# A change to a kernel

A Trainium2 kernel in raw Bass for eight cores. Each change is traced through the code before it is run; then its result is given, and at the end why.

## The inputs

The reference program's inputs, by name, type and shape, before any split over the cores:

~~~text
dense_ctx: float32 [512, 16]
ids: int32 [512, 39]
tbl_0: float32 [125000, 16]
tbl_1: float32 [1000, 16]
tbl_2: float32 [125000, 16]
tbl_3: float32 [125000, 16]
tbl_4: float32 [125000, 16]
tbl_5: float32 [125000, 16]
tbl_6: float32 [1250, 16]
tbl_7: float32 [1250, 16]
tbl_8: float32 [12500, 16]
tbl_9: float32 [1250, 16]
tbl_10: float32 [1000, 16]
tbl_11: float32 [12500, 16]
tbl_12: float32 [125000, 16]
tbl_13: float32 [125000, 16]
tbl_14: float32 [1000, 16]
tbl_15: float32 [1250, 16]
tbl_16: float32 [12500, 16]
tbl_17: float32 [1000, 16]
tbl_18: float32 [125000, 16]
tbl_19: float32 [12500, 16]
tbl_20: float32 [125000, 16]
tbl_21: float32 [125000, 16]
tbl_22: float32 [125000, 16]
tbl_23: float32 [125000, 16]
tbl_24: float32 [1000, 16]
tbl_25: float32 [125000, 16]
tbl_26: float32 [1000, 16]
tbl_27: float32 [12500, 16]
tbl_28: float32 [125000, 16]
tbl_29: float32 [12500, 16]
tbl_30: float32 [1250, 16]
tbl_31: float32 [1250, 16]
tbl_32: float32 [1000, 16]
tbl_33: float32 [1250, 16]
tbl_34: float32 [1250, 16]
tbl_35: float32 [12500, 16]
tbl_36: float32 [1250, 16]
tbl_37: float32 [12500, 16]
tbl_38: float32 [1250, 16]
W_top1: float32 [400, 512]
b_top1: float32 [512]
W_top2: float32 [512, 256]
b_top2: float32 [256]
W_top3: float32 [256, 1]
L0_rec_W0: float32 [128, 1521]
L0_rec_b0: float32 [128]
L0_rec_W1: float32 [128, 4992]
L0_rec_b1: float32 [128]
L0_rec_W2: float32 [128, 4992]
L0_rec_b2: float32 [128]
~~~

## The kernel

This version passes the check below. Parts that the changes do not touch are left out, as marked.

~~~python
from contextlib import ExitStack
import numpy as np
import concourse.bass as bass
from concourse import mybir
ALU = mybir.AluOpType
ACT = mybir.ActivationFunctionType
AX_X = mybir.AxisListType.X
F32 = mybir.dt.float32
F32R = mybir.dt.float32r
I32 = mybir.dt.int32
CORES = 8
P = 128
BANK = 512
BATCH, F, D = 512, 39, 16
H = 128
B = BATCH // CORES
TILE_B = P // D
TILES = B // TILE_B
SINGLES = 2
GATHERS = 3
GATHER_F = F // GATHERS
ROWS = TILE_B * GATHER_F
GROUP = P // F
GROUP_ROWS = GROUP * F
GROUPS = (TILES - SINGLES) // GROUP
GROUP_AT = SINGLES * GATHERS
NGATHER = GROUP_AT + GROUPS * TILE_B
UNITS = SINGLES + GROUPS
def unit_of(t):
    return t if t < SINGLES else SINGLES + (t - SINGLES) // GROUP
def tiles_of(u):
    first = u if u < SINGLES else SINGLES + (u - SINGLES) * GROUP
    return first, first + (1 if u < SINGLES else GROUP)
def gathers_of(u):
    first = u * GATHERS if u < SINGLES else GROUP_AT + (u - SINGLES) * TILE_B
    return first, first + (GATHERS if u < SINGLES else TILE_B)
NDELTA = (F + 1) // 2
PAIRS = NDELTA * F
CHUNK_DELTAS = P // F
PAIR_ROWS = CHUNK_DELTAS * F
PAIR_CHUNKS = -(-NDELTA // CHUNK_DELTAS)
PAD_PAIRS = PAIR_CHUNKS * PAIR_ROWS
QUAD_PARTS = [[(0, 2), (2, 4), (4, PAIR_CHUNKS)], [(0, 4), (4, PAIR_CHUNKS)]]
WRAPPED = F + NDELTA - 1
WRAPPED_ROWS = F + PAIR_CHUNKS * CHUNK_DELTAS - 1
JC = BANK // H
CHUNKS = -(-F // JC)
FIELDS = [list(range(c * JC, min(F, c * JC + JC))) for c in range(CHUNKS)]
VBANKS = 5
LAST_G2_BANK = (TILES * CHUNKS - VBANKS) % VBANKS
ACT_CHUNKS = [[1, 3, 5, 7, 9]] + [[1, 4, 6, 8]] * (TILES - 2) + [[0, 2, 4, 6]]
DVE_CHUNKS = [[c for c in range(CHUNKS) if c not in a] for a in ACT_CHUNKS]
NPROD = max(len(a) for a in ACT_CHUNKS)
G2_FIRST = 12
G2_FIELDS = [(0, G2_FIRST), (G2_FIRST, F + 1)]
FE = F + 1
K_TOP = 3
N1, N2 = 512, 256
M1, M2 = N1 // P, N2 // P
WIDE = 96
QUARTER = 32
QUARTERS = P // QUARTER
HALF_B = QUARTER
HALF_T = HALF_B // TILE_B
# ... lines 65 to 67 left out
NCOLS = COL_WT3 + M2
CONST_IDENT, CONST_TILE = 0, P
CONST_BSEL = CONST_TILE + TILE_B
CONST_JSEL = CONST_BSEL + TILE_B
CONST_FOLD = CONST_JSEL + GATHER_F
NCONST = CONST_FOLD + HALF_B
X0_AT = PAIR_CHUNKS * P
SIDE_X1, SIDE_G2 = 0, P
TURN_AT = 3
TURN_OUT_AT = 4
PAIR_PRODUCTS_AT = 2
FORM_AT = {(1, 1): 2, (3, 1): 3}
FIRST_AT = {(1, 3): 2, (1, 9): 3, (2, 4): 4, (3, 4): 5, (4, 4): 6, (5, 4): 7}
PRODUCTS_AT = {(1, 4): 2, (2, 0): 3, (2, 6): 4, (3, 6): 5, (4, 6): 6, (5, 6): 7}
G2_AT = {(2, 1): 0, (3, 1): 1, (4, 1): 2, (4, 9): 3, (5, 9): 4, (6, 9): 5, (7, 7): 6}
Z1_AT = 5
LAYER0_FROM = [5, 6] + [2] * (TILES - 2)
LAYER0_PARTS = [range(0, 3), range(3, 5), range(5, 7)]
SPREAD_IN = {2: 2, 4: 3}
Z3_TILE, Z3_AT = 6, 4
W1_AHEAD = [2] * 4 + [4] * (CHUNKS - 4)
LO_FIRST = 4
B1_AT = 4
WARM = [16, 4, 1, 0]
GATHER_STEPS = [0, 3, 6, TILE_B]
def parts_done(t, n):
    return sum(len(QUAD_PARTS[u]) for u in range(t)) + n
def x0_done(u):
    return 2 * min(u, SINGLES) + max(u - SINGLES, 0) + 1
def dve_chunk(t, c):
    return c in DVE_CHUNKS[t]
def sums_done(t, c):
    before = sum(len(FIELDS[x]) for u in range(t) for x in DVE_CHUNKS[u])
    return before + sum(len(FIELDS[x]) for x in DVE_CHUNKS[t] if x <= c)
def muls_done(t, k):
    before = sum(len(FIELDS[x]) for u in range(t) for x in ACT_CHUNKS[u])
    return before + sum(len(FIELDS[x]) for x in ACT_CHUNKS[t][:k + 1])
def partials_done(t, i):
    return sum(len(ACT_CHUNKS[u]) + 1 for u in range(t)) + i
def build_program():
    return bass.Bass("TRN2", target_bir_lowering=False)
def bass_dlrm(nc, table, index, consts, cols, w0, b1, w1, w2, dense, wt1_h, wt1_d, wt2_h, y):
    ctx = ExitStack()
    with ctx:
        def sb(name, shape, dt=F32):
            return ctx.enter_context(nc.sbuf_tensor(name, shape, dt))
        def sem(name):
            return ctx.enter_context(nc.semaphore(name))
# ... lines 116 to 128 left out
        spread = sb("spread", [P, TILES, TILE_B, FE])
# ... lines 130 to 132 left out
        x0_rows = nc.dram_tensor("x0_rows", (TILES - SINGLES, WRAPPED_ROWS, P), F32, kind="Internal").ap()
# ... lines 134 to 142 left out
        acc = sb("acc", [P, 2, 2 * H])
        prod = sb("prod", [P, 2, NPROD, JC * H])
        partial = sb("partial", [P, 2, JC * H])
        x2 = sb("x2", [P, 2, H])
        g2_flat = sb("g2_flat", [P, F * B + WIDE])
        g2_sb = g2_flat[:, 0:FE * B].rearrange("p (j b) -> p j b", b=B)
# ... lines 149 to 152 left out
        z1 = sb("z1", [P, WIDE])
        z3_parts = sb("z3_parts", [P, 2, H])
        z3 = sb("z3", [P, WIDE])
        dense_sb = sb("dense_sb", [D, WIDE])
        wt1 = sb("wt1", [P, K_TOP, N1])
        wt1_dense = sb("wt1_dense", [D, N1])
        wt2 = sb("wt2", [P, M1, N2])
        h1 = sb("h1", [P, M1, WIDE])
        h2 = sb("h2", [P, M2, WIDE])
        y_row = sb("y_row", [1, B])
        v = ctx.enter_context(nc.psum_tensor("v", [P, VBANKS, BANK], F32))
        quad_ps = ctx.enter_context(nc.psum_tensor("quad_ps", [P, 2 * BANK], F32))
        side = ctx.enter_context(nc.psum_tensor("side", [P, BANK], F32))
        x0_ps = [v[:, VBANKS - 1, 0:F] if u == 1 else quad_ps[:, X0_AT:X0_AT + GROUP_ROWS] for u in range(UNITS)]
        def quad_part_ps(t, a, b):
            if t == 0 and a < QUAD_PARTS[0][0][1]:
                return v[0:PAIR_ROWS, 1, a * P:b * P]
            return quad_ps[0:PAIR_ROWS, a * P:b * P]
        idle_ps = v[:, 0, 0:P]
        pair_first = quad_ps[0:PAIR_ROWS, BANK:BANK + P]
        x1_ps = [side[:, SIDE_X1:SIDE_X1 + P] if t < SINGLES else quad_ps[:, 0:P] for t in range(TILES)]
        g2_ps = [side[:, SIDE_G2:SIDE_G2 + TILE_B * FE]] * (TILES - 1) + [v[:, LAST_G2_BANK, 0:TILE_B * FE]]
        h1_ps = [quad_ps[:, (c // 2) * BANK + (c % 2) * WIDE:][:, 0:WIDE] for c in range(M1)]
        z3_parts_ps = [quad_ps[:, BANK:BANK + H], v[:, (LAST_G2_BANK + 1) % VBANKS, 0:H]]
        z3_ps = [quad_ps[:, BANK + H:BANK + H + HALF_B], side[:, 0:HALF_B]]
        h2_ps = [v[:, (LAST_G2_BANK + 2 + c) % VBANKS, 0:WIDE] for c in range(M2)]
        y_ps = v[0:1, (LAST_G2_BANK + 2 + M2) % VBANKS, 0:WIDE]
        s_index, s_const, s_cols, s_b1, s_w0 = (sem(n) for n in ("s_index", "s_const", "s_cols", "s_b1", "s_w0"))
        s_w1 = [sem(f"s_w1_{c}") for c in range(CHUNKS)]
        s_w2 = sem("s_w2")
        s_top, s_out = sem("s_top"), sem("s_out")
        s_field = [[sem(f"s_field{u}_{n}") for n in range(GATHERS)] for u in range(SINGLES)]
        s_gathered = [sem(f"s_gathered{u}") for u in range(SINGLES, UNITS)]
        s_x0_rows = [sem(f"s_x0_rows{t}") for t in range(SINGLES, TILES)]
        s_pairs = [sem(f"s_pairs{t}") for t in range(SINGLES, TILES)]
# ... lines 188 to 195 left out
        s_x0 = sem("s_x0")
        s_spread = sem("s_spread")
        s_spread_group = sem("s_spread_group")
        s_quad_t = sem("s_quad_t")
        s_quad_ps = sem("s_quad_ps")
        s_quad = sem("s_quad")
# ... lines 202 to 208 left out
        s_sum = sem("s_sum")
        s_mul = sem("s_mul")
        s_partial = sem("s_partial")
        s_x2 = sem("s_x2")
        s_g2_ps = sem("s_g2_ps")
        s_g2 = sem("s_g2")
        s_g2_last = sem("s_g2_last")
# ... lines 216 to 218 left out
        s_h1_ps, s_h2_ps, s_y_ps = sem("s_h1_ps"), sem("s_h2_ps"), sem("s_y_ps")
        s_h1_act, s_h1_dve, s_h2_act, s_h2_dve = (sem(n) for n in ("s_h1_act", "s_h1_dve", "s_h2_act", "s_h2_dve"))
        s_y = sem("s_y")
        def chunk_cols(c):
            return slice(FIELDS[c][0] * H, (FIELDS[c][-1] + 1) * H)
        block = ctx.enter_context(nc.Block())
        @block.sync
        def _(sp):
# ... lines 227 to 230 left out
            for c in range(CHUNKS):
# ... lines 232 to 235 left out
                sp.dma_start(w_raw[:, chunk_cols(c)], w1[:, chunk_cols(c)]).then_inc(s_w1[c], 16)
            def lay_w2(c):
                a, b = FIELDS[c][0] * H, (FIELDS[c + 1][-1] + 1) * H
                sp.dma_start(w2_sb[:, a:b], w2[:, a:b]).then_inc(s_w2, 16)
            def lay_rows(t):
                u = unit_of(t)
                row = (t - tiles_of(u)[0]) * F
                g, h = gathers_of(u)
                sp.wait_ge(s_gathered[u - SINGLES], 16 * TILE_B)
                for at, n in ((0, F), (F, WRAPPED_ROWS - F)):
                    sp.dma_start(x0_rows[t - SINGLES, at:at + n, :].rearrange("j (g d) -> j g d", d=D),
                                 emb[row:row + n, g:h, :]).then_inc(s_x0_rows[t - SINGLES], 16)
            def lay_pairs(t):
                rows = x0_rows[t - SINGLES, :, :]
                sp.wait_ge(s_x0_rows[t - SINGLES], 32)
                if t - 2 >= SINGLES:
                    sp.wait_ge(s_quad_rows, t - 1 - SINGLES)
                else:
                    sp.wait_ge(s_w0_sum, 1)
                for e in range(CHUNK_DELTAS):
                    second = bass.AP(tensor=rows.tensor, offset=rows.offset + e * P,
                                     ap=[[P, F], [CHUNK_DELTAS * P, PAIR_CHUNKS], [1, P]])
                    sp.dma_start(pair_second[e * F:(e + 1) * F, t % 2, :].rearrange("j (c p) -> j c p", p=P),
                                 second).then_inc(s_pairs[t - SINGLES], 16)
            for t in range(SINGLES, TILES):
                first, end = tiles_of(unit_of(t))
                if t == first:
                    lay_rows(t)
                lay_pairs(t)
                if t == first:
                    for other in range(first + 1, end):
                        lay_rows(other)
                if 2 * (t - SINGLES) < CHUNKS:
                    lay_w2(2 * (t - SINGLES))
            sp.wait_ge(s_zeros, 1)
            sp.dma_start(dense_sb[:, 0:B], dense).then_inc(s_top, 16)
            sp.dma_start(wt1_dense[:, :], wt1_d).then_inc(s_top, 16)
            sp.dma_start(wt1[:, :, :], wt1_h).then_inc(s_top, 16)
            sp.dma_start(wt2[:, :, :], wt2_h).then_inc(s_top, 16)
            sp.wait_ge(s_y, 1)
# ... lines 276 to 278 left out
        def _(pool):
            def gather(u, first=0, end=None):
                a, b = gathers_of(u)
                rows = ROWS if u < SINGLES else GROUP_ROWS
                for g in range(a + first, b if end is None else a + end):
                    nc.gpsimd.indirect_dma_start(
                        emb[0:rows, g, :], None, table,
                        bass.IndirectOffsetOnAxis(row_of[0:rows, g:g + 1], 0)).then_inc(
                            s_field[u][g - a] if u < SINGLES else s_gathered[u - SINGLES], 16)
            def spread_x0(t):
                pool.wait_ge(s_x0, x0_done(t))
                pool.wait_ge(s_ready, 1)
                nc.gpsimd.tensor_tensor(
                    spread[:, t, :, 0:F], tile_mask.unsqueeze(2).broadcast_to([P, TILE_B, F]),
                    x0[:, t, 0:F].unsqueeze(1).broadcast_to([P, TILE_B, F]), ALU.mult).then_inc(s_spread, 1)
            def sum_products(t):
                into, last = partial[:, t % 2, :], len(ACT_CHUNKS[t]) - 1
                for k in range(1, last + 1):
# ... lines 297 to 299 left out
                    elif t >= 2:
                        pool.wait_ge(s_x2, t - 1)
                    pool.wait_ge(s_mul, muls_done(t, k))
                    nc.gpsimd.tensor_tensor(into[:, 0:w], prod[:, t % 2, 0, 0:w] if k == 1 else into[:, 0:w],
                                            prod[:, t % 2, k, 0:w], ALU.add).then_inc(s_partial, 1)
                pool.wait_ge(s_partial, partials_done(t, last))
                nc.gpsimd.tensor_tensor(into[:, 0:2 * H], into[:, 0:2 * H], into[:, 2 * H:4 * H],
                                        ALU.add).then_inc(s_partial, 1)
            def finish_x2(t):
                into = partial[:, t % 2, :]
                pool.wait_ge(s_partial, partials_done(t, len(ACT_CHUNKS[t])))
                if t < TILES - 1:
                    pool.wait_ge(s_sum, sums_done(t, CHUNKS))
                    nc.gpsimd.tensor_tensor(into[:, 0:2 * H], into[:, 0:2 * H], acc[:, t % 2, :],
                                            ALU.add).then_inc(s_partial, 1)
                    pool.wait_ge(s_partial, partials_done(t + 1, 0))
                if t >= 2:
                    pool.wait_ge(s_g2_ps, t - 1)
                nc.gpsimd.tensor_tensor(x2[:, t % 2, :], into[:, 0:H], into[:, H:2 * H], ALU.add).then_inc(s_x2, 1)
            for one in (z1, z2, z3, dense_sb):
                nc.gpsimd.memset(one[:, B:WIDE], 0.0)
            for several in (h1, h2):
                ins = nc.gpsimd.memset(several[:, :, B:WIDE], 0.0)
            ins.then_inc(s_zeros, 1)
            pool.wait_ge(s_index, 16)
            nc.gpsimd.tensor_tensor(row_of[:, :], index_raw[:, 0, :], index_raw[:, 1, :], ALU.add).then_inc(s_row_of, 1)
# ... lines 326 to 339 left out
        def _(act):
            def w1_high(c):
                act.wait_ge(s_w1[c], 16)
                nc.scalar.activation(w1_hi[:, chunk_cols(c)], w_raw[:, chunk_cols(c)], ACT.Copy).then_inc(s_w1_hi, 1)
            def copy_x0(u):
                a, b = tiles_of(u)
                formed = x0_ps[u][:, 0:(b - a) * F].rearrange("p (t j) -> p t j", j=F)
                act.wait_ge(s_x0_ps, u + 1)
                nc.scalar.activation(x0[:, a:b, 0:F], formed, ACT.Copy).then_inc(s_x0, 1)
                if u < SINGLES:
                    nc.scalar.activation(x0[:, a:b, F:WRAPPED], formed[:, :, 0:WRAPPED - F], ACT.Copy).then_inc(s_x0, 1)
            def spread_part(u, n):
                a, b = tiles_of(u)
                if n == 0:
                    act.wait_ge(s_ready, 1)
                    act.wait_ge(s_x0, x0_done(u))
                nc.scalar.activation(spread[:, a:b, n, 0:F], x0[:, a:b, 0:F], ACT.Copy,
                                     scale=tile_mask[:, n:n + 1]).then_inc(s_spread_group, 1)
            def copy_quad(t):
                for part, (a, b) in enumerate(QUAD_PARTS[t]):
                    act.wait_ge(s_quad_ps, parts_done(t, part + 1))
                    nc.scalar.activation(quad[:, t % 2, a * P:b * P], quad_part_ps(t, a, b), ACT.Copy).then_inc(s_quad, 1)
            def x1_high(t):
                if t == 0:
                    act.wait_ge(s_cols, 16)
                act.wait_ge(s_x1_ps, t + 1)
                nc.scalar.activation(x1_hi[:, t, :], x1_ps[t], ACT.Identity,
                                     bias=col_sb[:, COL_B0:COL_B0 + 1]).then_inc(s_x1_hi, 1)
            def products(t, c):
                k = ACT_CHUNKS[t].index(c)
                act.wait_ge(s_v, t * CHUNKS + c + 1)
                if t >= 2 and k == 0:
                    act.wait_ge(s_x2, t - 1)
                for x, j in enumerate(FIELDS[c]):
                    nc.scalar.activation(prod[:, t % 2, k, x * H:(x + 1) * H],
                                         v[:, (t * CHUNKS + c) % VBANKS, x * H:(x + 1) * H],
                                         ACT.Copy, scale=x0[:, t, j:j + 1]).then_inc(s_mul, 1)
            def g2_out(t):
                act.wait_ge(s_g2_ps, t + 1)
                nc.scalar.activation(g2_sb[:, :, t * TILE_B:(t + 1) * TILE_B],
                                     g2_ps[t].rearrange("p (b j) -> p j b", b=TILE_B), ACT.Copy).then_inc(s_g2, 1)
            def z3_out(half):
                act.wait_ge(s_z3_parts_ps, half + 1)
                nc.scalar.activation(z3_parts[:, half, :], z3_parts_ps[half], ACT.Copy).then_inc(s_z3_parts, 1)
            def z3_full(half):
                act.wait_ge(s_z3_ps, half + 1)
                nc.scalar.activation(z3[:, half * HALF_B:(half + 1) * HALF_B], z3_ps[half], ACT.Identity,
                                     bias=b2_x16[:, 0:1]).then_inc(s_z3, 1)
            act.wait_ge(s_const, 16)
            nc.scalar.activation(choose[:, :, :, :], ident[0:GROUP_ROWS, 0:GROUP_ROWS].rearrange(
                "r (t j) -> r t j", j=F).unsqueeze(2).broadcast_to([GROUP_ROWS, GROUP, CHUNK_DELTAS, F]),
                ACT.Copy).then_inc(s_choose, 1)
            for c in range(2):
                w1_high(c)
            copy_x0(0)
            w1_high(2)
            copy_quad(0)
            w1_high(3)
            x1_high(0)
            copy_x0(1)
            nc.scalar.mul(b0_x16[:, :], col_sb[:, COL_B0:COL_B0 + 1], float(D)).then_inc(s_scaled, 1)
            nc.scalar.mul(b2_x16[:, :], col_sb[:, COL_B2:COL_B2 + 1], float(D)).then_inc(s_scaled, 1)
            for t in range(TILES):
                for c in range(CHUNKS):
                    if t == 0 and c + LO_FIRST < CHUNKS:
                        w1_high(c + LO_FIRST)
                    if c == TURN_OUT_AT and t + 1 < SINGLES:
# ... lines 407 to 411 left out
                    if c == LAYER0_FROM[t] + len(LAYER0_PARTS) and t + 1 < TILES:
                        x1_high(t + 1)
                    if not dve_chunk(t, c):
                        products(t, c)
                    if (t, c) in G2_AT:
                        g2_out(G2_AT[t, c])
                    if (t, c) == (Z3_TILE + 1, 1):
                        z3_out(0)
                    if (t, c) == (Z3_TILE + 1, 7):
                        z3_full(0)
                    if (t, c) == (TILES - 1, Z1_AT):
                        act.wait_ge(s_z1, TILES)
                        act.wait_ge(s_scaled, 2)
                        nc.scalar.activation(z1[:, 0:B], z1_raw[:, :], ACT.Identity,
                                             bias=b0_x16[:, 0:1]).then_inc(s_z1_full, 1)
            z3_out(1)
# ... lines 428 to 432 left out
            act.wait_ge(s_h2_ps, 1)
            nc.scalar.activation(h2[:, 0, 0:B], h2_ps[0][:, 0:B], ACT.Relu, bias=col_sb[:, COL_BT2:COL_BT2 + 1]).then_inc(s_h2_act, 1)
            act.wait_ge(s_y_ps, 1)
            nc.scalar.activation(y_row[:, :], y_ps[:, 0:B], ACT.Copy).then_inc(s_y, 1)
        @block.vector
        def _(dve):
            def w1_low(c):
                dve.wait_ge(s_w1_hi, c + 1)
                nc.vector.tensor_tensor(w1_lo[:, chunk_cols(c)], w_raw[:, chunk_cols(c)], w1_hi[:, chunk_cols(c)].bitcast(F32),
                                        ALU.subtract).then_inc(s_w1_lo, 1)
            def spread_emb(t):
                if t == 0:
                    dve.wait_ge(s_const, 16)
                for n in range(GATHERS):
                    dve.wait_ge(s_field[t][n], 16)
                    nc.vector.tensor_tensor(
                        emb_spread[:, t, n, :, :],
                        emb[0:ROWS, t * GATHERS + n, :].unsqueeze(1).broadcast_to([ROWS, TILE_B, D]),
                        sample_mask.unsqueeze(2).broadcast_to([ROWS, TILE_B, D]), ALU.mult).then_inc(s_emb_spread, 1)
            def pair_products(t):
                dve.wait_ge(s_x0, x0_done(t) + 1)
                one = x0[:, t, 0:F]
                for part in QUAD_PARTS[t]:
                    a, b = part[0] * CHUNK_DELTAS, min(part[1] * CHUNK_DELTAS, NDELTA)
                    shifted = bass.AP(tensor=one.tensor, offset=one.offset + a, ap=[one.ap[0], [1, b - a], [1, F]])
                    nc.vector.tensor_tensor(
                        quad_t[:, t % 2, a * F:b * F].rearrange("p (e j) -> p e j", j=F),
                        one.unsqueeze(1).broadcast_to([P, b - a, F]), shifted, ALU.mult).then_inc(s_quad_t, 1)
            def row_products(t):
                dve.wait_ge(s_pairs[t - SINGLES], 16 * CHUNK_DELTAS)
                dve.wait_ge(s_first, t - SINGLES + 1)
                dve.wait_ge(s_x1_ps, t - 1)
                nc.vector.tensor_tensor(
                    quad[:, t % 2, :].rearrange("q (c p) -> q c p", p=P),
                    pair_second[:, t % 2, :].rearrange("q (c p) -> q c p", p=P),
                    pair_first.unsqueeze(1).broadcast_to([PAIR_ROWS, PAIR_CHUNKS, P]),
                    ALU.mult).then_inc(s_quad_rows, 1)
            def x1_low(t):
                dve.wait_ge(s_x1_hi, t + 1)
                nc.vector.scalar_tensor_tensor(out=x1_lo[:, t, :], in0=x1_ps[t], scalar=col_sb[:, COL_B0:COL_B0 + 1],
                                               in1=x1_hi[:, t, :].bitcast(F32), op0=ALU.add,
                                               op1=ALU.subtract).then_inc(s_x1_lo, 1)
                nc.vector.tensor_reduce(z1_raw[:, t * TILE_B:(t + 1) * TILE_B],
                                        x1_ps[t].rearrange("p (b d) -> p b d", d=D), AX_X, ALU.add).then_inc(s_z1, 1)
            def sums(t, c):
                done = sums_done(t, c) - len(FIELDS[c])
                k = done - sums_done(t, -1)
                dve.wait_ge(s_v, t * CHUNKS + c + 1)
                if t == 0 and k == 0:
                    dve.wait_ge(s_b1, 16)
                if k == 0 and t >= 2:
                    dve.wait_ge(s_x2, t - 1)
                for x, j in enumerate(FIELDS[c]):
                    into = acc[:, t % 2, (k % 2) * H:(k % 2) * H + H]
                    term = v[:, (t * CHUNKS + c) % VBANKS, x * H:(x + 1) * H]
                    weight = x0[:, t, j:j + 1]
                    if k >= 2:
                        dve.wait_ge(s_sum, done - 1)
                    if k == 1:
                        nc.vector.tensor_scalar(into, term, weight, None, ALU.mult).then_inc(s_sum, 1)
                    else:
                        nc.vector.scalar_tensor_tensor(out=into, in0=term, scalar=weight,
                                                       in1=b1_row[:, :] if k == 0 else into,
                                                       op0=ALU.mult, op1=ALU.add).then_inc(s_sum, 1)
                    k += 1
                    done += 1
            for slot in range(2):
                nc.vector.memset(quad_t[:, slot, PAIRS:PAD_PAIRS], 0.0)
            dve.wait_ge(s_const, 16)
            nc.vector.tensor_copy(spread[:, :, :, F], tile_mask.unsqueeze(1).broadcast_to([P, TILES, TILE_B])).then_inc(s_ready, 1)
            dve.wait_ge(s_w0, 16)
            nc.vector.tensor_tensor(w0_sum[:, :], w0_raw[:, 0, :], w0_raw[:, 1, :], ALU.add).then_inc(s_w0_sum, 1)
            w1_low(0)
            spread_emb(0)
            w1_low(1)
            pair_products(0)
            w1_low(2)
            spread_emb(1)
            w1_low(3)
            x1_low(0)
            for t in range(TILES):
                for c in range(CHUNKS):
                    if t == 0 and c + LO_FIRST < CHUNKS:
                        w1_low(c + LO_FIRST)
                    if c == PAIR_PRODUCTS_AT and t + 1 < SINGLES:
                        pair_products(t + 1)
                    if dve_chunk(t, c):
                        sums(t, c)
                    if c == LAYER0_FROM[t] + len(LAYER0_PARTS) and t + 1 < TILES:
                        x1_low(t + 1)
                    if (t, c) in PRODUCTS_AT:
                        row_products(PRODUCTS_AT[t, c])
            t = TILES - 1
            dve.wait_ge(s_g2_ps, TILES)
            for n, (a, b) in enumerate(G2_FIELDS):
                nc.vector.tensor_copy(g2_sb[:, a:b, t * TILE_B:(t + 1) * TILE_B],
                                      g2_ps[t].rearrange("p (b j) -> p j b", b=TILE_B)[:, a:b, :]).then_inc(s_g2_last, 1)
            dve.wait_ge(s_h1_ps, 2)
            for c in range(M1 // 2, M1):
                nc.vector.tensor_scalar(h1[:, c, 0:B], h1_ps[c][:, 0:B], col_sb[:, COL_BT1 + c:COL_BT1 + c + 1], 0.0,
                                        ALU.add, ALU.max).then_inc(s_h1_dve, 1)
            dve.wait_ge(s_h2_ps, 2)
            nc.vector.tensor_scalar(h2[:, 1, 0:B], h2_ps[1][:, 0:B], col_sb[:, COL_BT2 + 1:COL_BT2 + 2], 0.0,
                                    ALU.add, ALU.max).then_inc(s_h2_dve, 1)
        @block.tensor
        def _(pe):
            def form_x0(u):
                a, b = tiles_of(u)
                if u >= SINGLES:
                    pe.wait_ge(s_quad, parts_done(SINGLES, 0))
                    pe.wait_ge(s_x0, x0_done(u) - 1)
                    if u > SINGLES:
                        pe.wait_ge(s_quad_rows, tiles_of(u)[0] - SINGLES)
                if u < SINGLES:
                    for n in range(GATHERS):
                        pe.wait_ge(s_emb_spread, u * GATHERS + n + 1)
                        ins = nc.tensor.matmul(x0_ps[u][:, n * GATHER_F:(n + 1) * GATHER_F],
                                               emb_spread[:, u, n, :, :].rearrange("r b d -> r (b d)"), field_select,
                                               start=True, stop=True)
                else:
                    g, h = gathers_of(u)
                    pe.wait_ge(s_gathered[u - SINGLES], 16 * TILE_B)
                    ins = nc.tensor.transpose(x0_ps[u], emb[:, g:h, :].rearrange("r g d -> r (g d)"),
                                              ident[0:GROUP_ROWS, 0:GROUP_ROWS])
                ins.then_inc(s_x0_ps, 1)
            def form_first(t):
                u = unit_of(t)
                pe.wait_ge(s_choose, 1)
                pe.wait_ge(s_x0, x0_done(u))
                if t > SINGLES:
                    pe.wait_ge(s_quad_rows, t - SINGLES)
                g, h = gathers_of(u)
                at = t - tiles_of(u)[0]
                nc.tensor.matmul(pair_first, choose[:, at, :, :].rearrange("r e j -> r (e j)"),
                                 emb[:, g:h, :].rearrange("r g d -> r (g d)"), start=True, stop=True).then_inc(s_first, 1)
            def turn_pairs(t):
                if t > 0:
                    pe.wait_ge(s_quad, parts_done(t, 0))
                    pe.wait_ge(s_x0, x0_done(t) + 1)
                for part, (a, b) in enumerate(QUAD_PARTS[t]):
                    pe.wait_ge(s_quad_t, parts_done(t, part + 1))
                    for c in range(a, b):
                        ins = nc.tensor.transpose(quad_part_ps(t, c, c + 1),
                                                  quad_t[:, t % 2, c * PAIR_ROWS:(c + 1) * PAIR_ROWS], ident)
                    ins.then_inc(s_quad_ps, 1)
            def layer0(t, chunks):
                if t == 0:
                    pe.wait_ge(s_w0_sum, 1)
                elif chunks[0] == 0:
                    if t == SINGLES:
                        pe.wait_ge(s_quad, parts_done(SINGLES, 0))
                    else:
                        pe.wait_ge(s_z1, t)
                for c in chunks:
                    if t < SINGLES:
                        pe.wait_ge(s_quad, parts_done(t, [c < b for a, b in QUAD_PARTS[t]].index(True) + 1))
                    else:
                        pe.wait_ge(s_quad_rows, t - SINGLES + 1)
                    ins = nc.tensor.matmul(x1_ps[t], w0_sum[:, c * H:(c + 1) * H], quad[:, t % 2, c * P:(c + 1) * P],
                                           start=(c == 0), stop=(c == PAIR_CHUNKS - 1))
                if chunks[-1] == PAIR_CHUNKS - 1:
                    ins.then_inc(s_x1_ps, 1)
            def layer1(t, c):
                g = t * CHUNKS + c
                if c == 0:
                    pe.wait_ge(s_x1_hi, t + 1)
                if t == 0:
                    pe.wait_ge(s_w1_lo, c + 1)
                if g == VBANKS - 1:
                    pe.wait_ge(s_x0, 4)
                if g >= VBANKS:
                    u, e = divmod(g - VBANKS, CHUNKS)
                    if dve_chunk(u, e):
                        pe.wait_ge(s_sum, sums_done(u, e))
                    else:
                        pe.wait_ge(s_mul, muls_done(u, ACT_CHUNKS[u].index(e)))
                out = v[:, g % VBANKS, 0:len(FIELDS[c]) * H]
                nc.tensor.matmul(out, x1_hi[:, t, :], w1_hi[:, chunk_cols(c)], start=True, stop=False)
                nc.tensor.matmul(out, x1_hi[:, t, :], w1_lo[:, chunk_cols(c)], start=False, stop=False)
                if c == 0:
                    pe.wait_ge(s_x1_lo, t + 1)
                nc.tensor.matmul(out, x1_lo[:, t, :], w1_hi[:, chunk_cols(c)], start=False, stop=True).then_inc(s_v, 1)
            def form_g2(t, terms=()):
                if t < SINGLES:
                    pe.wait_ge(s_spread, t + 1)
                else:
                    pe.wait_ge(s_spread_group, TILE_B * (unit_of(t) - SINGLES + 1))
                if t == 0:
                    pe.wait_ge(s_z1, SINGLES)
                elif t < TILES - 1:
                    pe.wait_ge(s_g2, t)
                over = spread[:, t, :, :].rearrange("p b j -> p (b j)")
                pe.wait_ge(s_x2, t + 1)
                for n, (term, added) in enumerate([(x2[:, t % 2, :], None), *terms]):
                    if added is not None:
                        pe.wait_ge(s_sum, added)
                    ins = nc.tensor.matmul(g2_ps[t], term, over, start=(n == 0), stop=(n == len(terms)))
                ins.then_inc(s_g2_ps, 1)
            def z3_terms(half, fields):
                for j in fields:
                    q = j % QUARTERS
                    ins = nc.tensor.matmul(z3_parts_ps[half][q * QUARTER:(q + 1) * QUARTER, :],
                                           g2_sb[:, j, half * HALF_B:(half + 1) * HALF_B], w2_sb[:, j * H:(j + 1) * H],
                                           start=(j < QUARTERS), stop=(j >= F - QUARTERS))
                if fields[-1] == F - 1:
                    ins.then_inc(s_z3_parts_ps, 1)
            def fold_z3(half):
                pe.wait_ge(s_z3_parts, half + 1)
                nc.tensor.matmul(z3_ps[half], z3_parts[:, half, :], parts_fold, start=True, stop=True).then_inc(s_z3_ps, 1)
            def keep_warm(n):
                for _ in range(n):
                    nc.tensor.matmul(idle_ps, ident, ident, start=True, stop=True)
            pe.wait_ge(s_const, 16)
            keep_warm(WARM[0])
            form_x0(0)
            keep_warm(WARM[1])
            turn_pairs(0)
            keep_warm(WARM[2])
            layer0(0, range(PAIR_CHUNKS))
            form_x0(1)
            keep_warm(WARM[3])
            for t in range(TILES):
                for c in range(CHUNKS):
                    layer1(t, c)
                    if c == TURN_AT and t + 1 < SINGLES:
                        turn_pairs(t + 1)
                    if 0 <= c - LAYER0_FROM[t] < len(LAYER0_PARTS) and t + 1 < TILES:
# ... lines 660 to 662 left out
                    if (t, c) in FIRST_AT:
                        form_first(FIRST_AT[t, c])
                    if (t, c) == (Z3_TILE, Z3_AT):
                        pe.wait_ge(s_w2, 16 * (CHUNKS // 2))
                        pe.wait_ge(s_g2, HALF_T)
                        pe.wait_ge(s_quad_rows, TILES - SINGLES)
                        z3_terms(0, range(F))
                    if (t, c) == (Z3_TILE + 1, 5):
                        fold_z3(0)
                    if (t, c) in G2_AT:
                        form_g2(G2_AT[t, c])
            def add_z2(chunks):
                for c in chunks:
                    nc.tensor.matmul(h1_ps[c], wt1[:, 1, c * P:(c + 1) * P], z2[:, :], start=False, stop=False,
                                     skip_group_check=True)
            pe.wait_ge(s_zeros, 1)
            pe.wait_ge(s_z1_full, 1)
            pe.wait_ge(s_top, 64)
            pe.wait_ge(s_z3, 1)
            for c in range(M1):
                nc.tensor.matmul(h1_ps[c], wt1[:, 0, c * P:(c + 1) * P], z1[:, :], start=(c % 2 == 0), stop=False,
                                 skip_group_check=True)
            for c in range(M1):
                nc.tensor.matmul(h1_ps[c], wt1_dense[:, c * P:(c + 1) * P], dense_sb[:, :], start=False, stop=False,
                                 skip_group_check=True)
            t, added = TILES - 1, sums_done(TILES - 1, CHUNKS)
            halves = [(added - sums_done(t, -1)) % 2, (added - sums_done(t, -1) + 1) % 2]
            pe.wait_ge(s_sum, sums_done(t, VBANKS + LAST_G2_BANK))
            form_g2(t, terms=[(acc[:, t % 2, h * H:(h + 1) * H], added - 1 + n) for n, h in enumerate(halves)])
            pe.wait_ge(s_mul, muls_done(TILES - 1, CHUNKS))
            pe.wait_ge(s_g2, TILES - 1)
            for n, (a, b) in enumerate(G2_FIELDS):
                pe.wait_ge(s_g2_last, n + 1)
                z3_terms(1, range(a, min(b, F)))
            add_z2(range(M1 // 2))
            fold_z3(1)
            add_z2(range(M1 // 2, M1))
            pe.wait_ge(s_z3, 2)
            for c in range(M1):
                ins = nc.tensor.matmul(h1_ps[c], wt1[:, 2, c * P:(c + 1) * P], z3[:, :], start=False, stop=True,
                                       skip_group_check=True)
                if c % 2 == 1:
                    ins.then_inc(s_h1_ps, 1)
            for c in range(M2):
                for k in range(M1):
                    if c == 0 and k < M1 // 2:
                        pe.wait_ge(s_h1_act, k + 1)
                    elif c == 0:
                        pe.wait_ge(s_h1_dve, k - M1 // 2 + 1)
                    ins = nc.tensor.matmul(h2_ps[c], wt2[:, k, c * P:(c + 1) * P], h1[:, k, :], start=(k == 0),
                                           stop=(k == M1 - 1))
                ins.then_inc(s_h2_ps, 1)
            for k in range(M2):
                pe.wait_ge(s_h2_dve if k else s_h2_act, 1)
                ins = nc.tensor.matmul(y_ps, col_sb[:, COL_WT3 + k:COL_WT3 + k + 1], h2[:, k, :], start=(k == 0),
                                       stop=(k == M2 - 1))
            ins.then_inc(s_y_ps, 1)
def constants():
    out = np.zeros((P, NCONST), np.float32)
    out[:, CONST_IDENT:CONST_IDENT + P] = np.eye(P, dtype=np.float32)
    for p in range(P):
        out[p, CONST_TILE + p // D] = 1.0
        out[p, CONST_FOLD + p % HALF_B] = 1.0
    for r in range(ROWS):
        out[r, CONST_BSEL + r // GATHER_F] = 1.0
        out[r, CONST_JSEL + r % GATHER_F] = 1.0
    return out
def gather_layout(fields):
    out = np.zeros((GROUP_ROWS, NGATHER), fields.dtype)
    singles = fields[:SINGLES * TILE_B].reshape(SINGLES, TILE_B, GATHERS, GATHER_F)
    out[:ROWS, :GROUP_AT] = singles.transpose(1, 3, 0, 2).reshape(ROWS, GROUP_AT)
    groups = fields[SINGLES * TILE_B:].reshape(GROUPS, GROUP, TILE_B, F)
    out[:, GROUP_AT:] = groups.transpose(1, 3, 0, 2).reshape(GROUP_ROWS, GROUPS * TILE_B)
    return out
def pair_layout(w):
    rows = np.zeros((PAD_PAIRS, H), np.float32)
    for q in range(PAIRS):
        delta, j = divmod(q, F)
        rows[q] = w[:, j, (j + delta) % F]
    return rows.reshape(PAIR_CHUNKS, PAIR_ROWS, H).transpose(1, 0, 2).reshape(PAIR_ROWS, PAIR_CHUNKS * H)
def columns(a):
    return np.asarray(a).reshape(-1, P).T
def kernel(**inputs):
# ... lines 746 to 748 left out
    def given(name, each):
        each = [np.ascontiguousarray(a) for a in each]
        for c in range(CORES):
            maps[c][f"in_{name}_dram"] = each[c % len(each)]
        return nc.dram_tensor(f"in_{name}_dram", each[0].shape, mybir.dt.from_np(each[0].dtype), kind="ExternalInput").ap()
# ... lines 754 to 768 left out
    wt1 = np.asarray(inputs["W_top1"])
    wt2 = np.asarray(inputs["W_top2"])
    y = nc.dram_tensor("out_y_dram", (1, B), F32, kind="ExternalOutput").ap()
# ... lines 772 to 780 left out
~~~

## The check

Each version is built for the chip and then run in the instruction-level simulator with its race detector on. The run must end, and the outputs must be finite and agree with the reference within bounds. A version can fail by a data race, a semaphore race, a deadlock, NaN or inf, wrong values, a read of memory that it has not written, or a refusal by the build. The simulator fills memory that was never written with NaN and refuses most reads of bytes that still belong to an earlier tile.

## Change 1, to the kernel above

~~~diff
--- before.py
+++ after.py
@@ -47,8 +47,11 @@
 CHUNKS = -(-F // JC)
 FIELDS = [list(range(c * JC, min(F, c * JC + JC))) for c in range(CHUNKS)]
 VBANKS = 5
-LAST_G2_BANK = (TILES * CHUNKS - VBANKS) % VBANKS
-ACT_CHUNKS = [[1, 3, 5, 7, 9]] + [[1, 4, 6, 8]] * (TILES - 2) + [[0, 2, 4, 6]]
+V_AT, SIDE_AT, QUAD_AT = [2, 3, 0, 1, 6], 4, [7, 5]
+LAST_G2_AT, STRIPS = 2, 4
+STRIP_B = TILE_B // STRIPS
+STRIP = P // STRIPS
+ACT_CHUNKS = [[1, 3, 5, 7, 9]] + [[2, 5, 8]] * 2 + [[1, 4, 6, 8]] * 4 + [[0, 2, 4]]
 DVE_CHUNKS = [[c for c in range(CHUNKS) if c not in a] for a in ACT_CHUNKS]
 NPROD = max(len(a) for a in ACT_CHUNKS)
 G2_FIRST = 12
@@ -71,17 +74,19 @@
 CONST_JSEL = CONST_BSEL + TILE_B
 CONST_FOLD = CONST_JSEL + GATHER_F
 NCONST = CONST_FOLD + HALF_B
-X0_AT = PAIR_CHUNKS * P
+X0_AT = (PAIR_CHUNKS - QUAD_PARTS[1][0][1]) * P
 SIDE_X1, SIDE_G2 = 0, P
-TURN_AT = 3
-TURN_OUT_AT = 4
-PAIR_PRODUCTS_AT = 2
-FORM_AT = {(1, 1): 2, (3, 1): 3}
-FIRST_AT = {(1, 3): 2, (1, 9): 3, (2, 4): 4, (3, 4): 5, (4, 4): 6, (5, 4): 7}
-PRODUCTS_AT = {(1, 4): 2, (2, 0): 3, (2, 6): 4, (3, 6): 5, (4, 6): 6, (5, 6): 7}
+SPREAD_EMB_AT = 0
+PAIR_PRODUCTS_AT = 3
+TURN_AT = 4
+TURN_OUT_AT = 5
+FORM_AT = {(0, 1): 1, (1, 1): 2, (3, 2): 3}
+FIRST_AT = {(1, 3): 2, (1, 9): 3, (2, 4): 4, (3, 5): 5, (4, 4): 6, (5, 4): 7}
+PRODUCTS_AT = {(1, 4): 2, (2, 0): 3, (2, 6): 4, (3, 7): 5, (4, 6): 6, (5, 6): 7}
 G2_AT = {(2, 1): 0, (3, 1): 1, (4, 1): 2, (4, 9): 3, (5, 9): 4, (6, 9): 5, (7, 7): 6}
 Z1_AT = 5
-LAYER0_FROM = [5, 6] + [2] * (TILES - 2)
+W2_AT = {4: (0, 2), 5: (4, 6, 8)}
+LAYER0_FROM = [6, 6] + [2] * (TILES - 2)
 LAYER0_PARTS = [range(0, 3), range(3, 5), range(5, 7)]
 SPREAD_IN = {2: 2, 4: 3}
 Z3_TILE, Z3_AT = 6, 4
@@ -89,7 +94,7 @@
 LO_FIRST = 4
 B1_AT = 4
 WARM = [16, 4, 1, 0]
-GATHER_STEPS = [0, 3, 6, TILE_B]
+GATHER_STEPS = [0, 4, TILE_B]
 def parts_done(t, n):
     return sum(len(QUAD_PARTS[u]) for u in range(t)) + n
 def x0_done(u):
@@ -160,23 +165,29 @@
         h1 = sb("h1", [P, M1, WIDE])
         h2 = sb("h2", [P, M2, WIDE])
         y_row = sb("y_row", [1, B])
-        v = ctx.enter_context(nc.psum_tensor("v", [P, VBANKS, BANK], F32))
-        quad_ps = ctx.enter_context(nc.psum_tensor("quad_ps", [P, 2 * BANK], F32))
-        side = ctx.enter_context(nc.psum_tensor("side", [P, BANK], F32))
-        x0_ps = [v[:, VBANKS - 1, 0:F] if u == 1 else quad_ps[:, X0_AT:X0_AT + GROUP_ROWS] for u in range(UNITS)]
+        ps = ctx.enter_context(nc.psum_tensor("ps", [P, 8, BANK], F32))
+        side = ps[:, SIDE_AT, :]
+        quad_ps = [ps[:, at, :] for at in QUAD_AT]
+        def v(g):
+            return ps[:, V_AT[g % VBANKS], :]
+        x0_ps = [quad_ps[1][:, X0_AT:X0_AT + GROUP_ROWS] for u in range(UNITS)]
         def quad_part_ps(t, a, b):
+            half = QUAD_PARTS[1][0][1]
             if t == 0 and a < QUAD_PARTS[0][0][1]:
-                return v[0:PAIR_ROWS, 1, a * P:b * P]
-            return quad_ps[0:PAIR_ROWS, a * P:b * P]
-        idle_ps = v[:, 0, 0:P]
-        pair_first = quad_ps[0:PAIR_ROWS, BANK:BANK + P]
-        x1_ps = [side[:, SIDE_X1:SIDE_X1 + P] if t < SINGLES else quad_ps[:, 0:P] for t in range(TILES)]
-        g2_ps = [side[:, SIDE_G2:SIDE_G2 + TILE_B * FE]] * (TILES - 1) + [v[:, LAST_G2_BANK, 0:TILE_B * FE]]
-        h1_ps = [quad_ps[:, (c // 2) * BANK + (c % 2) * WIDE:][:, 0:WIDE] for c in range(M1)]
-        z3_parts_ps = [quad_ps[:, BANK:BANK + H], v[:, (LAST_G2_BANK + 1) % VBANKS, 0:H]]
-        z3_ps = [quad_ps[:, BANK + H:BANK + H + HALF_B], side[:, 0:HALF_B]]
-        h2_ps = [v[:, (LAST_G2_BANK + 2 + c) % VBANKS, 0:WIDE] for c in range(M2)]
-        y_ps = v[0:1, (LAST_G2_BANK + 2 + M2) % VBANKS, 0:WIDE]
+                return v(1)[0:PAIR_ROWS, a * P:b * P]
+            if a < half:
+                return quad_ps[0][0:PAIR_ROWS, a * P:b * P]
+            return quad_ps[1][0:PAIR_ROWS, (a - half) * P:(b - half) * P]
+        idle_ps = v(0)[:, 0:P]
+        pair_first = quad_ps[1][0:PAIR_ROWS, 0:P]
+        x1_ps = [side[:, SIDE_X1:SIDE_X1 + P] if t < SINGLES else quad_ps[0][:, 0:P] for t in range(TILES)]
+        g2_ps = side[:, SIDE_G2:SIDE_G2 + TILE_B * FE]
+        g2_last_ps = ps[:, LAST_G2_AT:LAST_G2_AT + STRIPS, 0:STRIP_B * FE]
+        h1_ps = [quad_ps[0][:, c * WIDE:(c + 1) * WIDE] for c in range(M1)]
+        z3_parts_ps = [quad_ps[1][:, 0:H], v(2)[:, 0:H]]
+        z3_ps = [quad_ps[1][:, H:H + HALF_B], v(3)[:, 0:HALF_B]]
+        h2_ps = [v(4)[:, 0:WIDE], side[:, 0:WIDE]]
+        y_ps = quad_ps[1][0:1, 0:WIDE]
         s_index, s_const, s_cols, s_b1, s_w0 = (sem(n) for n in ("s_index", "s_const", "s_cols", "s_b1", "s_w0"))
         s_w1 = [sem(f"s_w1_{c}") for c in range(CHUNKS)]
         s_w2 = sem("s_w2")
@@ -265,8 +276,8 @@
                 if t == first:
                     for other in range(first + 1, end):
                         lay_rows(other)
-                if 2 * (t - SINGLES) < CHUNKS:
-                    lay_w2(2 * (t - SINGLES))
+                for c in W2_AT.get(t, ()):
+                    lay_w2(c)
             sp.wait_ge(s_zeros, 1)
             sp.dma_start(dense_sb[:, 0:B], dense).then_inc(s_top, 16)
             sp.dma_start(wt1_dense[:, :], wt1_d).then_inc(s_top, 16)
@@ -372,12 +383,12 @@
                     act.wait_ge(s_x2, t - 1)
                 for x, j in enumerate(FIELDS[c]):
                     nc.scalar.activation(prod[:, t % 2, k, x * H:(x + 1) * H],
-                                         v[:, (t * CHUNKS + c) % VBANKS, x * H:(x + 1) * H],
+                                         v(t * CHUNKS + c)[:, x * H:(x + 1) * H],
                                          ACT.Copy, scale=x0[:, t, j:j + 1]).then_inc(s_mul, 1)
             def g2_out(t):
                 act.wait_ge(s_g2_ps, t + 1)
                 nc.scalar.activation(g2_sb[:, :, t * TILE_B:(t + 1) * TILE_B],
-                                     g2_ps[t].rearrange("p (b j) -> p j b", b=TILE_B), ACT.Copy).then_inc(s_g2, 1)
+                                     g2_ps.rearrange("p (b j) -> p j b", b=TILE_B), ACT.Copy).then_inc(s_g2, 1)
             def z3_out(half):
                 act.wait_ge(s_z3_parts_ps, half + 1)
                 nc.scalar.activation(z3_parts[:, half, :], z3_parts_ps[half], ACT.Copy).then_inc(s_z3_parts, 1)
@@ -396,7 +407,6 @@
             copy_quad(0)
             w1_high(3)
             x1_high(0)
-            copy_x0(1)
             nc.scalar.mul(b0_x16[:, :], col_sb[:, COL_B0:COL_B0 + 1], float(D)).then_inc(s_scaled, 1)
             nc.scalar.mul(b2_x16[:, :], col_sb[:, COL_B2:COL_B2 + 1], float(D)).then_inc(s_scaled, 1)
             for t in range(TILES):
@@ -415,9 +425,9 @@
                         products(t, c)
                     if (t, c) in G2_AT:
                         g2_out(G2_AT[t, c])
-                    if (t, c) == (Z3_TILE + 1, 1):
+                    if (t, c) == (Z3_TILE, 7):
                         z3_out(0)
-                    if (t, c) == (Z3_TILE + 1, 7):
+                    if (t, c) == (Z3_TILE, 9):
                         z3_full(0)
                     if (t, c) == (TILES - 1, Z1_AT):
                         act.wait_ge(s_z1, TILES)
@@ -484,7 +494,7 @@
                     dve.wait_ge(s_x2, t - 1)
                 for x, j in enumerate(FIELDS[c]):
                     into = acc[:, t % 2, (k % 2) * H:(k % 2) * H + H]
-                    term = v[:, (t * CHUNKS + c) % VBANKS, x * H:(x + 1) * H]
+                    term = v(t * CHUNKS + c)[:, x * H:(x + 1) * H]
                     weight = x0[:, t, j:j + 1]
                     if k >= 2:
                         dve.wait_ge(s_sum, done - 1)
@@ -507,13 +517,14 @@
             w1_low(1)
             pair_products(0)
             w1_low(2)
-            spread_emb(1)
             w1_low(3)
             x1_low(0)
             for t in range(TILES):
                 for c in range(CHUNKS):
                     if t == 0 and c + LO_FIRST < CHUNKS:
                         w1_low(c + LO_FIRST)
+                    if c == SPREAD_EMB_AT and t + 1 < SINGLES:
+                        spread_emb(t + 1)
                     if c == PAIR_PRODUCTS_AT and t + 1 < SINGLES:
                         pair_products(t + 1)
                     if dve_chunk(t, c):
@@ -525,8 +536,9 @@
             t = TILES - 1
             dve.wait_ge(s_g2_ps, TILES)
             for n, (a, b) in enumerate(G2_FIELDS):
-                nc.vector.tensor_copy(g2_sb[:, a:b, t * TILE_B:(t + 1) * TILE_B],
-                                      g2_ps[t].rearrange("p (b j) -> p j b", b=TILE_B)[:, a:b, :]).then_inc(s_g2_last, 1)
+                nc.vector.tensor_copy(
+                    g2_sb[:, a:b, t * TILE_B:(t + 1) * TILE_B].rearrange("p j (s b) -> p s j b", b=STRIP_B),
+                    g2_last_ps.rearrange("p s (b j) -> p s j b", b=STRIP_B)[:, :, a:b, :]).then_inc(s_g2_last, 1)
             dve.wait_ge(s_h1_ps, 2)
             for c in range(M1 // 2, M1):
                 nc.vector.tensor_scalar(h1[:, c, 0:B], h1_ps[c][:, 0:B], col_sb[:, COL_BT1 + c:COL_BT1 + c + 1], 0.0,
@@ -543,6 +555,8 @@
                     pe.wait_ge(s_x0, x0_done(u) - 1)
                     if u > SINGLES:
                         pe.wait_ge(s_quad_rows, tiles_of(u)[0] - SINGLES)
+                elif u > 0:
+                    pe.wait_ge(s_quad, parts_done(u, 0))
                 if u < SINGLES:
                     for n in range(GATHERS):
                         pe.wait_ge(s_emb_spread, u * GATHERS + n + 1)
@@ -598,36 +612,39 @@
                     pe.wait_ge(s_x1_hi, t + 1)
                 if t == 0:
                     pe.wait_ge(s_w1_lo, c + 1)
-                if g == VBANKS - 1:
-                    pe.wait_ge(s_x0, 4)
                 if g >= VBANKS:
                     u, e = divmod(g - VBANKS, CHUNKS)
                     if dve_chunk(u, e):
                         pe.wait_ge(s_sum, sums_done(u, e))
                     else:
                         pe.wait_ge(s_mul, muls_done(u, ACT_CHUNKS[u].index(e)))
-                out = v[:, g % VBANKS, 0:len(FIELDS[c]) * H]
+                out = v(g)[:, 0:len(FIELDS[c]) * H]
                 nc.tensor.matmul(out, x1_hi[:, t, :], w1_hi[:, chunk_cols(c)], start=True, stop=False)
                 nc.tensor.matmul(out, x1_hi[:, t, :], w1_lo[:, chunk_cols(c)], start=False, stop=False)
                 if c == 0:
                     pe.wait_ge(s_x1_lo, t + 1)
                 nc.tensor.matmul(out, x1_lo[:, t, :], w1_hi[:, chunk_cols(c)], start=False, stop=True).then_inc(s_v, 1)
-            def form_g2(t, terms=()):
+            def form_g2(t):
                 if t < SINGLES:
                     pe.wait_ge(s_spread, t + 1)
                 else:
                     pe.wait_ge(s_spread_group, TILE_B * (unit_of(t) - SINGLES + 1))
                 if t == 0:
                     pe.wait_ge(s_z1, SINGLES)
-                elif t < TILES - 1:
+                else:
                     pe.wait_ge(s_g2, t)
-                over = spread[:, t, :, :].rearrange("p b j -> p (b j)")
                 pe.wait_ge(s_x2, t + 1)
-                for n, (term, added) in enumerate([(x2[:, t % 2, :], None), *terms]):
-                    if added is not None:
-                        pe.wait_ge(s_sum, added)
-                    ins = nc.tensor.matmul(g2_ps[t], term, over, start=(n == 0), stop=(n == len(terms)))
-                ins.then_inc(s_g2_ps, 1)
+                nc.tensor.matmul(g2_ps, x2[:, t % 2, :], spread[:, t, :, :].rearrange("p b j -> p (b j)"),
+                                 start=True, stop=True).then_inc(s_g2_ps, 1)
+            def last_g2(term, first=False, last=False):
+                t = TILES - 1
+                for n in range(STRIPS):
+                    rows = slice(n * STRIP, (n + 1) * STRIP)
+                    ins = nc.tensor.matmul(
+                        g2_last_ps[:, n, :], term[rows, :],
+                        spread[rows, t, n * STRIP_B:(n + 1) * STRIP_B, :].rearrange("p b j -> p (b j)"),
+                        start=first, stop=last)
+                return ins
             def z3_terms(half, fields):
                 for j in fields:
                     q = j % QUARTERS
@@ -649,7 +666,6 @@
             turn_pairs(0)
             keep_warm(WARM[2])
             layer0(0, range(PAIR_CHUNKS))
-            form_x0(1)
             keep_warm(WARM[3])
             for t in range(TILES):
                 for c in range(CHUNKS):
@@ -667,7 +683,7 @@
                         pe.wait_ge(s_g2, HALF_T)
                         pe.wait_ge(s_quad_rows, TILES - SINGLES)
                         z3_terms(0, range(F))
-                    if (t, c) == (Z3_TILE + 1, 5):
+                    if (t, c) == (Z3_TILE, 8):
                         fold_z3(0)
                     if (t, c) in G2_AT:
                         form_g2(G2_AT[t, c])
@@ -680,16 +696,25 @@
             pe.wait_ge(s_top, 64)
             pe.wait_ge(s_z3, 1)
             for c in range(M1):
-                nc.tensor.matmul(h1_ps[c], wt1[:, 0, c * P:(c + 1) * P], z1[:, :], start=(c % 2 == 0), stop=False,
+                nc.tensor.matmul(h1_ps[c], wt1[:, 0, c * P:(c + 1) * P], z1[:, :], start=(c == 0), stop=False,
                                  skip_group_check=True)
-            for c in range(M1):
-                nc.tensor.matmul(h1_ps[c], wt1_dense[:, c * P:(c + 1) * P], dense_sb[:, :], start=False, stop=False,
-                                 skip_group_check=True)
+            def add_dense(chunks):
+                for c in chunks:
+                    nc.tensor.matmul(h1_ps[c], wt1_dense[:, c * P:(c + 1) * P], dense_sb[:, :], start=False, stop=False,
+                                     skip_group_check=True)
+            add_dense(range(M1 // 2))
             t, added = TILES - 1, sums_done(TILES - 1, CHUNKS)
-            halves = [(added - sums_done(t, -1)) % 2, (added - sums_done(t, -1) + 1) % 2]
-            pe.wait_ge(s_sum, sums_done(t, VBANKS + LAST_G2_BANK))
-            form_g2(t, terms=[(acc[:, t % 2, h * H:(h + 1) * H], added - 1 + n) for n, h in enumerate(halves)])
-            pe.wait_ge(s_mul, muls_done(TILES - 1, CHUNKS))
+            last_half = (added - sums_done(t, -1) - 1) % 2
+            pe.wait_ge(s_spread_group, TILE_B * GROUPS)
+            pe.wait_ge(s_g2, TILES - 1)
+            pe.wait_ge(s_mul, muls_done(t, len(ACT_CHUNKS[t]) - 1))
+            pe.wait_ge(s_sum, added - 1)
+            last_g2(acc[:, t % 2, (1 - last_half) * H:(2 - last_half) * H], first=True)
+            pe.wait_ge(s_x2, TILES)
+            last_g2(x2[:, t % 2, :])
+            pe.wait_ge(s_sum, added)
+            last_g2(acc[:, t % 2, last_half * H:(last_half + 1) * H], last=True).then_inc(s_g2_ps, 1)
+            add_dense(range(M1 // 2, M1))
             pe.wait_ge(s_g2, TILES - 1)
             for n, (a, b) in enumerate(G2_FIELDS):
                 pe.wait_ge(s_g2_last, n + 1)
~~~

### Trace

1. Hunks in order.
- Constants: `V_AT, SIDE_AT, QUAD_AT = [2, 3, 0, 1, 6], 4, [7, 5]`; the `ACT_CHUNKS` lists; `LAST_G2_AT, STRIPS = 2, 4`.
- Schedule: `X0_AT` is 384; `FORM_AT`, `FIRST_AT`, `PRODUCTS_AT`, `TURN_*`, `W2_AT`, `LAYER0_FROM`, `GATHER_STEPS` move.
- PSUM: one `ps` of 8 banks.
- SP: `lay_w2` at t=4 and 5.
- ACT: the `v(...)` form, earlier `z3_out(0)`/`z3_full(0)`, and the early `copy_x0(1)` removed.
- DVE: `spread_emb(1)` moves into the loop; the last G2 copy reads four banks.
- PE: `form_x0(1)` waits on `s_quad`; the `s_x0, 4` wait leaves `layer1`; `last_g2` is new; `add_dense` is split; `h1` starts with `c == 0`.

2. PSUM map. v(0..4) are banks 2, 3, 0, 1, 6; side is 4; quad halves are 7 and 5. All eight banks are distinct. `x0_ps` takes columns 384 to 501 of bank 5, inside 512. Quad parts of t=0 fall in bank 3 (256 columns), bank 7 (256:512) and bank 5 (0:384). Those of t=1 fall in bank 7 (0:512) and bank 5 (0:384). No view crosses a bank except `g2_last_ps`.

3. Removed wait `pe.wait_ge(s_x0, 4)`. It protected `x0_ps[1]` in a v bank. That view is now in bank 5, so v(4) has no such reader. Does `form_x0(1)` collide with quad reads in bank 5? `pe.wait_ge(s_quad, parts_done(u, 0))` is 3 for u=1, so all three copies of tile 0 are finished. `turn_pairs(1)` waits `s_x0` for x0_done(1)+1 = 4, after both copies out of bank 5.

4. Order around (0,1). DVE runs `spread_emb(1)` at c=0 before `sums(0, 0)`; PE forms x0(1) at (0,1), needing `s_emb_spread` 4 to 6. DVE reaches those after `x1_low(0)` and `w1_low(4)`, whose producers precede them. `pair_products(1)` at c=3 follows `sums(0, 2)`, which needs only layer1(0,2). `turn_pairs(1)` at c=4 needs `s_quad_t` 5, and layer1(0,4) needs no freed bank. The uses of `FORM_AT` in ACT and PE are left out and are not guessed at. No cycle shows in the printed lines.

5. Layer 0 timing. Tile 1 chunks run at c=6, 7, 8; `x1_high(1)` and `x1_low(1)` come at c=9. Group 3 forms at (3,2). Its bank 5 writes wait for `s_quad_rows` >= tiles_of(3)[0]-2 = 3, reached by `row_products(4)` at (2,6). `form_first(5)` at (3,5) waits `s_x0` for x0_done(3) = 6. The moved places line up.

6. `ACT_CHUNKS`. Tiles 1 and 2 have [2,5,8], tiles 3 to 6 have [1,4,6,8], tile 7 has [0,2,4]. The counts in `partials_done` are len+1 per tile: k=1..last gives len-1 increments, the fold one, the accumulator add one. This matches for len 3. A few lines of `sum_products` are left out, so its width handling is not judged.

7. `W2_AT`: chunk pairs (0,2) at t=4 and (4,6,8) at t=5 are five DMAs, 80 increments. `pe.wait_ge(s_w2, 16 * (CHUNKS // 2))` is 80. The waiter is at (6,4), and SP at t=5 needs `s_quad_rows` 2, so this closes.

8. Early z3. `z3_terms(0)` at (6,4) writes bank 5 after `s_quad_rows` >= 6, so `pair_first` is dead. `s_g2` 4 comes from `g2_out(3)` at (4,9). ACT reads at (6,7); `fold_z3(0)` at (6,8) waits `s_z3_parts`; `z3_full(0)` is at (6,9). PE reaches (6,8) without needing anything later on ACT.

9. Last G2. Strip n contracts 32 partitions, which hold samples 2n and 2n+1, into bank 2+n; four row tiles write four different banks. The zero mask elsewhere makes the other partitions contribute nothing, so values are kept. Bank 2 last held g=75 (c=5) and bank 3 g=76 (c=6), both DVE chunks, covered by `s_sum` >= added-1. Bank 4: `s_g2` >= 7. Bank 5: `s_z3` >= 1. Each bank gets one start, then two adds. After added-1 sums, the half `1 - last_half` is final; the other waits for `added`.

10. The DVE copy reads [p, s, j, b], three free dims, from PSUM and writes SBUF with the same order and counts (4, fields, 2). The operand has one PSUM input, which VectorE allows. Element s, j, b lands at sample 56+2s+b. Correct.

11. Late banks. `z3_parts_ps[1]` is bank 0 (c=7, DVE) and `z3_ps[1]` bank 1 (c=8); both are covered by `s_sum` = added. `h2_ps` uses banks 6 and 4, `y_ps` bank 5; the bank 4 and 5 readers finished with `s_g2_last` 2, and bank 6 held c=9, also covered.

12. `h1_ps`. Before, `(c // 2) * BANK` put c=0,1 in one bank and c=2,3 in another. Now `[quad_ps[0][:, c * WIDE:(c + 1) * WIDE] for c in range(M1)]` puts columns 0:384 all in bank 7. Is accumulation intact? Only c=0 starts; the rest find bits cleared and overwrite first, then add. Values are intact.

13. Who touches bank 7 at the end? PE's last loop issues c=0, 1, 2, 3 into bank 7, with `if c % 2 == 1: ins.then_inc(s_h1_ps, 1)` unchanged. After c=1 the count is 1, while c=2 and c=3 still write bank 7 with no wait between them. ACT produces `s_h1_act` for k=0 and 1 (`if c == 0 and k < M1 // 2: pe.wait_ge(s_h1_act, k + 1)`); its reads are in the left-out lines. The count of 1 has no other printed user, since DVE waits for 2.

14. Could the left-out ACT wait be 2? Then DVE's side remains. `dve.wait_ge(s_h1_ps, 2)` is followed at once by reads of `h1_ps[2]` and `h1_ps[3]`, all 128 partitions of bank 7. DVE waits on nothing from ACT. ACT's reads of `h1_ps[0]` and `h1_ps[1]` are in the same bank and all quadrants, and PE asks for `s_h1_act` and `s_h1_dve` only afterwards. The Trainium skill's PSUM page counts any two engines in one bank and quadrant as a collision, disjoint columns and read against read included. With an ACT wait of 1, PE's writes of c=2 and 3 also meet ACT's reads.

15. Does the kernel elsewhere order by bank rather than by bytes? `form_x0(1)` waits on `s_quad` although columns 384:501 and 0:384 are disjoint, and `form_g2(0)` waits `s_z1` although `side` columns 0:128 and 128:448 are disjoint. The h1 stage is where that discipline is dropped.

16. Weighing: no deadlock, wrong value or illegal operand was found in printed lines. The one fault is the shared bank 7 at the h1 evacuation, where no printed wait keeps PE and ACT, or ACT and DVE, apart. The unseen ACT lines could only help by ordering ACT against DVE as well. The forecast is a PSUM bank conflict reported as a data race.

Verdict before the run: it fails with a data race (chance of passing: 20 in 100).

### Result

The version failed with a data race.

~~~text
PsumBankConflict: PSUM bank conflict (core 0): Activation READ(ps) and the earlier PE WRITE(ps) both use PSUM bank 7, partitions 0-31, and nothing orders them: the earlier instruction is PE instruction #460 and engine Activation is only synchronized with PE instructions through #458.
Prior Instruction I-1822 :  PE Matmult out=[dt.float32@ps_set+3872:[[4096, 128], [1, 96]]] in=[dt.float32@z3_set:[[96, 128], [1, 96]], dt.float32@wt1_set+1408:[[1536, 128], [1, 128]]] start_tensor_calc=False stop_tensor_calc=True tile_size=(128, 128) tile_position=(0, 0)  update:S[s_h1_ps]++1
Current Instruction I-580 : ACT Activation out=[dt.float32@h1_set:[[384, 128], [1, 64]]] in=[dt.float32@ps_set+3584:[[4096, 128], [1, 64]], dt.float32@col_sb_set+2:[[10, 128], [1, 1]], 1, 0] func=ActivationFunctionType.Relu  update:S[s_h1_act]++1
~~~

## Trying a fix

Steps 13 and 14 found it: offset 3872 is `h1_ps[3]`, PE #460, against ACT's read of `h1_ps[0]` at 3584, synchronized through #458, c=1's count. `s_h1_ps` must follow c=3, and DVE must follow ACT's second read. All four chunks keep bank 7.

~~~diff
--- before.py
+++ after.py
@@ -540,5 +540,6 @@
                     g2_sb[:, a:b, t * TILE_B:(t + 1) * TILE_B].rearrange("p j (s b) -> p s j b", b=STRIP_B),
                     g2_last_ps.rearrange("p s (b j) -> p s j b", b=STRIP_B)[:, :, a:b, :]).then_inc(s_g2_last, 1)
-            dve.wait_ge(s_h1_ps, 2)
+            dve.wait_ge(s_h1_ps, 1)
+            dve.wait_ge(s_h1_act, M1 // 2)
             for c in range(M1 // 2, M1):
                 nc.vector.tensor_scalar(h1[:, c, 0:B], h1_ps[c][:, 0:B], col_sb[:, COL_BT1 + c:COL_BT1 + c + 1], 0.0,
@@ -727,6 +728,5 @@
                 ins = nc.tensor.matmul(h1_ps[c], wt1[:, 2, c * P:(c + 1) * P], z3[:, :], start=False, stop=True,
                                        skip_group_check=True)
-                if c % 2 == 1:
-                    ins.then_inc(s_h1_ps, 1)
+            ins.then_inc(s_h1_ps, 1)
             for c in range(M2):
                 for k in range(M1):
~~~

The only count of `s_h1_ps` now comes with c=3, so ACT reads bank 7 after PE's last write, and DVE reads it after both ACT reads. No cycle arises: ACT needs nothing from DVE there, and PE waits for both only after its increment. The left-out ACT wait is likely 1, as #458 suggests; a wait for 2 would deadlock. The later banks 6, 4 and 5 look ordered, so passing is likely. Chance of passing: 87 in 100.

The patched version passed the check.

The run confirms that one count after c=3 closes the reported conflict, with the DVE wait for both ACT reads in place; the patched version was not run on a chip. This cures the fault and keeps all of `h1_ps` in bank 7. It gives up ACT's overlap with PE's writes of c=2 and c=3, and DVE's with ACT's reads. The pass bears out the left-out ACT wait, taken as likely 1. The DVE wait was not tested alone.

## Why change 1 failed

The deciding rule is in the Trainium skill's page on PSUM: two engines on one bank and quadrant at the same time collide whatever the columns, reads against reads included.

Before the change, `(c // 2) * BANK` gave c=0 and 1 one bank and c=2 and 3 another, so each count of `s_h1_ps` ended one bank's writes, and ACT and DVE read different banks.

A chip could be harmed: overlapping accesses raise `PSUM_COLLISION` and mostly corrupt reads (not run).

The trace in hindsight. Step 13 decided it, and it holds. The ACT wait was in left-out lines, so the step inferred it from the count's lack of another printed user; the message's synchronization point bears that out.

Step 14's second pair, ACT and DVE both reading bank 7, is not named by the message and was not run without its wait. The patched version orders it with `dve.wait_ge(s_h1_act, M1 // 2)`.

To carry over. When PSUM accumulators are packed into fewer banks, check for each bank and 32-partition quadrant that every access by one engine is ordered against every access by another. Either the count that releases a reader comes after the last write there, or the later writes wait for that reader; two readers on different engines need an order too. Disjoint columns do not help.
